# A change to a kernel

A Trainium2 kernel in Tile. Each change is traced through the code before it is run; then its result is given, and at the end why.

## The kernel

This version passes the check below. Parts that the changes do not touch are left out, as marked.

~~~python
import math
from contextlib import ExitStack
import numpy as np
import concourse.bass as bass
import concourse.tile as tile
from concourse import mybir
from concourse.bass import IndirectOffsetOnAxis, ds
from concourse.masks import make_identity
F32 = mybir.dt.float32
FR = mybir.dt.float32r
BF = mybir.dt.bfloat16
I32 = mybir.dt.int32
# ... lines 13 to 18 left out
T = 1024
E = 128
H = 512
NT = 8
NH = 4
# ... lines 24 to 29 left out
class Builder:
    def __init__(self, nc, tc, ctx, aps, nb, exact):
        self.nc, self.tc, self.aps, self.nb, self.exact = nc, tc, aps, nb, exact
# ... lines 33 to 37 left out
        self.mem = pool("mem", 1)
        self.dram = pool("dram", 1, space=DRAM)
        self.psum = pool("psum", 1, space=PSUM)
        self.rings = {"s": "012", "o": "3", "sl": "4", "ol": "5", "mP": "6", "mE": "7"}
# ... lines 42 to 57 left out
        self.st, self.wst, self.bst, self.xo = {}, {}, {}, {}
# ... lines 59 to 62 left out
    def t(self, tag, shape, dt=F32):
        return self.mem.tile(shape, dt, tag=tag, name=self.nm(tag.replace(".", "")))
    def s(self, tag, shape, dt=F32):
        tag = tag + self.lane
        return self.sm.tile(shape, dt, tag=tag, name=self.nm(tag))
    def dt(self, shape, name):
        n = self.nm("d" + name)
        return self.dram.tile(shape, F32, tag=n, name=n)
    def bank(self, ring, shape=(128, 512)):
        r = self.rings[ring]
        tag = "b" + r[self.ringn[ring] % len(r)]
        self.ringn[ring] += 1
        return self.psum.tile(list(shape), F32, tag=tag, name=self.nm(tag))
    def dma(self, out, in_):
        fix = lambda a: a.bitcast(F32) if a.dtype == FR else a
        self.nc.sync.dma_start(fix(out), fix(in_))
    def load(self, name, tag=None):
        ap = self.aps[name]
        t = self.t(tag or "c." + name, list(ap.shape))
        self.dma(t, ap)
        return t
# ... lines 84 to 95 left out
    def clear(self, x, eng=None):
        (eng or self.nc.vector).tensor_copy(x, self.zero[0 : x.shape[0]].broadcast_to(list(x.shape)))
# ... lines 98 to 117 left out
        st = self.s("bnst", [128, NH, 6])
# ... lines 119 to 171 left out
    def mm3(self, out, wh, wl, xh, xl):
        mm = self.nc.tensor.matmul
        mm(out, wh, xh, start=True, stop=False)
        mm(out, wl, xh, start=False, stop=False)
        mm(out, wh, xl, start=False, stop=True)
    def out_proj(self, b, h, oF, w, ring="mE"):
        p = self.bank(ring, (128, 4, 128))
        for i in range(4):
            self.nc.tensor.matmul(p[:, i], oF[:, 128 * i : 128 * i + 128], w, start=True, stop=True)
        x = self.xh(b, h)
        self.nc.vector.tensor_tensor(x, p, x, ALU.add)
# ... lines 183 to 244 left out
    def load_q(self, d, p, dm=None):
# ... lines 246 to 250 left out
        if i == 0:
            self.dma(self.qa[0:96, 0:2], src)
            if sh is not None:
                self.dma(self.qa[96:100, 0:2], sh)
        else:
            for s in range(2):
                self.dma(q[s][0:96], src[:, s])
                if sh is not None:
# ... lines 259 to 266 left out
    def absq(self, st, h, q, tag):
        a = self.t(tag, [128, H], FR)
        self.nc.vector.scalar_tensor_tensor(a, q, -1.0, q, ALU.mult, ALU.max)
        st["aq", h] = a
    def absmax(self, st, h, k, n):
        nc = self.nc
        if h == 0:
            st["km"] = self.s(f"km{n}", [n, 4])
        nc.vector.tensor_reduce(st["km"][:, 2 * h : 2 * h + 1], k, AX.X, ALU.max)
        nc.vector.tensor_reduce(st["km"][:, 2 * h + 1 : 2 * h + 2], k, AX.X, ALU.min)
        if h == 1:
            km, kn = self.s(f"ka{n}", [n, 1]), self.s(f"kb{n}", [n, 4])
            nc.vector.scalar_tensor_tensor(kn, st["km"], -1.0, st["km"], ALU.mult, ALU.max)
            nc.vector.tensor_reduce(km, kn, AX.X, ALU.max)
            return km
# ... lines 282 to 294 stand in the diff
        mx = self.t("M.oU", [128, 16, NT])
        for p in range(2):
            q = self.load_q(st["dq"], p)
            for s in range(2):
                g = 2 * s + p
                k = self.load_k(st["dk"][4 * g : 4 * g + 4])
                for c in range(4):
                    for t in range(NT):
                        m2 = self.s("m2", [128, 2])
                        for i in range(2):
                            ps = self.bank("s")
                            nc.tensor.matmul(ps, q[s][0:96, 128 * t : 128 * t + 128], k[c][0:96, H * i : H * i + H], start=True, stop=True)
                            nc.vector.tensor_reduce(m2[:, i : i + 1], ps, AX.X, ALU.max)
                        nc.vector.tensor_tensor(mx[:, 4 * g + c, t : t + 1], m2[:, 0:1], m2[:, 1:2], ALU.max)
        pt = self.bank("o", (128, 128))
        nc.tensor.transpose(pt, mx.rearrange("p h t -> p (h t)"), self.ident)
        m = self.t("M.nmx", [128, 128], FR)
        nc.vector.tensor_scalar(m, pt, -1.0, None, ALU.mult)
        st["dm"] = self.dt([16, T], "dm")
        self.dma(st["dm"].rearrange("h (t q) -> (h t) q", q=128), m)
    def wide(self, st, kof, qof, vof, causal, KR):
        nc = self.nc
        d = st["do"] = self.dt([8, 2, 2, 8, T], "do")
        for p in range(2):
            oU = self.t("M.oU", [128, T])
            kk = [kof(2 * s + p) for s in range(2)]
            qq = qof(p)
            for half in range(2):
                po = self.bank("o")
                ktiles = range(4 * half + 4) if causal else range(NT)
                units = [(s, j, c) for s in range(2) for j in ktiles for c in range(4)]
                es = {}
                offs = lambda j: max(0, 128 * (j - 4 * half)) if causal else 0
                def pv(s, j):
                    off = offs(j)
                    for c in range(4):
                        nc.tensor.matmul(
                            po[32 * c : 32 * c + 32, off:], vof(s, p, c, j), es.pop((s, j, c))[:, off:],
                            start=(s, j) == (0, 0), stop=(s, j) == (1, ktiles[-1]),
                            tile_position=(0, 32 * c), skip_group_check=True,
                        )
# ... lines 336 to 357 left out
    def wide_epi(self, st, b, wo, check):
        nc = self.nc
        d = st["do"]
        D = self.t("E.D", [128, 128])
        R = self.t("E.R", [128, 128])
        oG = self.t("E.oG", [128, T])
        Rb = self.t("E.Rb", [128, T])
        dr = self.dt([16, T], "dr")
        for p in range(2):
            self.dma(D[64 * p : 64 * p + 64], d[:, 1, p, 0].rearrange("cs (q n) -> cs q n", q=8))
        self.dma(oG, d[:, 0].rearrange("cs p x n -> cs (p x) n"))
        yield 5
        if check:
            self.range_check(D, R)
        nc.vector.reciprocal(R, D)
        for p in range(2):
            self.dma(dr.rearrange("(cs p) (q n) -> p cs q n", p=2, q=8)[p], R[64 * p : 64 * p + 64])
        yield 4
        self.dma(Rb, dr.rearrange("a (o n) -> a o n", o=1).broadcast_to([16, 8, T]))
        yield 5
        for h in range(2):
            s = slice(H * h, H * h + H)
            nc.vector.tensor_tensor(oG[:, s], oG[:, s], Rb[:, s], ALU.mult)
            self.out_proj(b, h, oG[:, s], wo)
            yield 2
    def range_check(self, D, g):
        n = D.shape[0]
        self.nc.gpsimd.tensor_scalar(g, D, DMIN, None, ALU.is_ge)
        self.nc.gpsimd.tensor_tensor(self.ok[0:n], self.ok[0:n], g, ALU.mult)
    def a_setup(self):
        nc = self.nc
        self.aaw = self.split("aa_w", ("AC.0", "AC.1"), "P.y")
        self.aa_wv = self.load("aa_wv", "AC.2")
        self.aa_bv = self.bcast("aa_bv", "AC.3")
# ... lines 392 to 402 stand in the diff
    def a_pro(self, b, h):
        nc = self.nc
        y = self.t("P.y", [128, NH, E])
        self.layernorm(self.xh(b, h), y)
# ... lines 407 to 409 left out
        kh = self.t("P.y", [128, H], FR)
        kl = self.t("P.lo", [128, H], FR)
        yT = self.t("P.uT", [128, H])
        nc.vector.tensor_copy(yT, p)
        nc.scalar.copy(kh, yT)
        nc.gpsimd.tensor_tensor(kl, yT, kh.bitcast(F32), ALU.subtract)
        yield 3
        pq = self.bank("mP")
        self.mm3(pq, *self.aaw, kh, kl)
        qh, ql = self.split_psum(pq, 128, ("P.u", "P.r1"), act=False)
        yield 3
        st = self.st.setdefault(b, {})
        st["dq"] = self.scratch((qh, qh, ql), 16, 8, "dq", T, st.get("dq"), H * h)
        st["dk"] = self.scratch((kh, kl, kh), 16, 8, "dk", T, st.get("dk"), H * h)
# ... lines 424 to 434 stand in the diff
            km = self.absmax(st, h, yT, 128)
            yield 2
            if h == 1:
                self.bound(st, km, "P.uT")
                yield 2
    def a_main(self, b):
# ... lines 441 to 447 stand in the diff
    def a_epi(self, b):
        return self.wide_epi(self.st[b], b, self.aa_wo, not self.exact)
    def fold(self, w, scale):
        self.nc.vector.tensor_scalar(w, w, scale, None, ALU.mult)
    def g_setup(self):
# ... lines 453 to 455 left out
        dn = self.load("ab_down", "P.y")
        up = self.load("ab_up", "P.uT")
        p = self.bank("mP", (128, 64))
        nc.tensor.matmul(p, dn, up, start=True, stop=True)
        nc.vector.tensor_copy(self.gw[:, 128:192], p)
        self.fold(self.gw, self.load("ab_n1"))
        self.gwo = self.load("ab_gwo")
        self.ropeg = (self.load("c_cosg"), self.load("c_sing"))
        self.vg = self.t("VG", [128, 2, NT, 4, 48])
# ... lines 465 to 468 left out
        self.lw = self.load("ab_lw")
        self.fold(self.lw, self.load("ab_n2"))
        self.lwo = self.load("ab_lwo")
        self.ropel = (self.load("c_cosl"), self.load("c_sinl"))
# ... lines 473 to 475 left out
    def qkv_rope(self, u, w, rope, h):
        nc = self.nc
        uT = self.t("P.uT", [128, H])
# ... lines 479 to 490 left out
        r1 = self.t("P.r1", [128, NH, 20, 8])
# ... lines 492 to 507 left out
    def g_pro(self, b, h):
# ... lines 509 to 513 left out
        st = self.st[b]
# ... lines 515 to 524 left out
        qh, ql = self.split_psum(self.transpose4(qk), 128, ("P.u", "P.lo"))
        st["dq"] = self.scratch((qh, qh, ql), 16, 8, "dq", T, st.get("dq"), H * h)
        yield 3
        kh, kl = self.split_psum(self.transpose4(qk, 128, 32), 32, ("P.k",))
        st["dk"] = self.scratch((kh, kl, kh), 4, 8, "dkg", T, st.get("dk"), H * h)
        yield 3
    def g_main(self, b):
        st = self.st[b]
        k = self.load_k(st["dk"], 1)
        vof = lambda s, p, c, j: self.vg[:, b % 2, j, c, 16 * s : 16 * s + 32]
        yield from self.wide(st, lambda g: k, lambda p: self.load_q(st["dq"], p), vof, True, 96)
    def g_epi(self, b):
        return self.wide_epi(self.st[b], b, self.gwo, False)
    def l_pro(self, b, h):
        nc = self.nc
        x1 = self.xh(b, h)
        st = self.wst.setdefault(("l", b), {"back": 32})
# ... lines 542 to 552 left out
        qh, ql = self.split_psum(self.transpose4(qk), 128, ("P.u", "P.lo"))
        yield 2
        pk = self.transpose4(qk, 128, 32)
        kh, kl = self.split_psum(pk, 32, ("P.k",), pad=(32, 0) if h == 0 else (0, 0))
        yield 2
        pv = self.transpose4(qkv, 160, 32)
        self.win_v(st, h, pv, 0, 32, None)
        self.win_scratch(st, h, qh, ql, kh, kl, 4)
# ... lines 561 to 576 stand in the diff
                q[0:64].rearrange("p g (m q) -> p (g m) q", q=64),
# ... lines 578 to 584 stand in the diff
            self.clear(k[64:128].rearrange("p c m k -> p (c m k)"))
            nc.vector.tensor_copy(
                k[0:64].rearrange("p c m k -> p (c m) k"), m.rearrange("p (o k) -> p o k", o=1).broadcast_to([64, 16, 96])
            )
# ... lines 589 to 597 stand in the diff
            nc.vector.memset(self.vT[32:48, a : a + 16], 0.0)
    def win_v(self, st, h, p, r, n, bias):
        nc = self.nc
        o = self.vT[r : r + n, st["back"] + H * h : st["back"] + H * h + H]
        if bias is None:
# ... lines 603 to 605 left out
    def win_scratch(self, st, h, qh, ql, kh, kl, nk):
        st["dq"] = self.scratch((qh, qh, ql), 16, 8, "dqw", T, st.get("dq"), H * h)
        st["dk"] = self.scratch((kh, kl, kh), nk, 8, "dkw", T + 32, st.get("dk"), 0 if h == 0 else st["back"] + H)
    def win_max(self, st, wk):
        nc = self.nc
        wq = self.wq
        mx = self.s("mxw", [64, 4, 4, 4])
        for pr in range(2):
            for g in range(4):
                for m in range(4):
                    ps = self.bank("sl", (128, 2, 96))
                    nc.tensor.matmul(ps[0:64], wq[pr][0:112, g, 64 * m : 64 * m + 64], wk[0:112, 2 * pr : 2 * pr + 2, m], start=True, stop=True)
                    nc.vector.tensor_reduce(mx[:, 2 * pr : 2 * pr + 2, g, m], ps[0:64], AX.X, ALU.max)
        pt = self.bank("sl", (64, 64))
        nc.tensor.transpose(pt, mx.rearrange("p c g m -> p (c g m)"), self.ident[0:64, 0:64])
        nm = self.s("nmw", [64, 64], FR)
        nc.vector.tensor_scalar(nm, pt, -1.0, None, ALU.mult)
        d = self.dt([64, 64], "dmw")
        self.dma(d, nm)
        for pr in range(2):
            self.dma(wq[pr][112:114], d.rearrange("(pr c g m) q -> pr c g (m q)", pr=2, c=2, g=4)[pr])
    def win_epi(self, b, half, wo, check):
        nc = self.nc
        D = self.t("L.D", [64, 128])
        R = self.t("L.R", [64, 128])
        oUf = self.oUw.rearrange("p g q n -> p (g q n)")
        self.dma(D, oUf.rearrange("(a x) n -> a x n", x=16)[:, 8])
        if check:
            self.range_check(D, R)
        nc.vector.reciprocal(R, D)
        dr = self.dt([8, 1024], "drw")
        self.dma(dr.rearrange("a (q n) -> (a q) n", q=8), R)
        self.dma(self.Rbw, dr.rearrange("a (o n) -> a o n", o=1).broadcast_to([8, 16, 1024]))
# ... lines 639 to 642 left out
            self.dma(d[:, :, c].rearrange("s x d n -> (s x) d n"), oUf[32 * c : 32 * c + 32])
        yield 0
        for s in range(2):
            self.dma(
# ... lines 647 to 676 stand in the diff
                nc.tensor.transpose(pv[0:96, m], self.vT[r : r + n, o : o + 96], self.ident[r : r + n, r : r + n])
            for s in range(2):
                src = pv[0:96, 2 * s : 2 * s + 2].rearrange("p m (j o d) -> p m j o d", o=1, d=8).broadcast_to([96, 2, nk, 4 // nk, 8])
# ... lines 680 to 714 stand in the diff
            )
            if q2 == 1:
                epi = self.win_epi(b, half, wo, shift and not self.exact)
                next(epi)
                yield 1
        yield 9
        for _ in epi:
# ... lines 722 to 724 left out
    def la_setup(self):
        self.lawq = self.split("la_wq", ("AC.0", "AC.1"), "L.m")
        self.lawkv = self.split("la_wkv", ("AC.2", "AC.3"), "L.m")
        self.lawo = self.load("la_wo", "AC.4")
        self.labo = self.bcast("la_bo", "AC.5")
        self.labq = self.load("la_bq")
        self.labkv = self.load("la_bkv")
        self.laex = self.load("c_laex")
        if self.exact:
            return
        self.bones = self.load("c_bones", "c.bones")
    def la_pro(self, b, h):
        nc = self.nc
        st = self.wst.setdefault(("a", b), {"back": 16})
# ... lines 739 to 746 left out
        qh = self.t("P.u", [128, H], FR)
        ql = self.t("P.r1", [128, H], FR)
        nc.scalar.activation(qh, p, AF.Identity, bias=self.labq)
        nc.vector.scalar_tensor_tensor(ql, p, self.labq, qh.bitcast(F32), ALU.add, ALU.subtract)
        yield 2
        if not self.exact:
            self.absq(st, h, qh.bitcast(F32), ("P.qkv", "P.uT")[h])
        p = self.bank("mP")
        self.mm3(p[0:48], *self.lawkv, yh, yl)
        kk = self.t("P.k", [80, H + 16], FR)
        kh, kl = kk[0:16], kk[64:80]
        o = 16 if h == 0 else 0
        for k in (kh, kl):
            self.clear(k[:, 0:16] if h == 0 else k[:, H : H + 16])
        nc.scalar.activation(kh[:, o : o + H], p[0:16], AF.Identity, bias=self.labkv[0:16])
        nc.vector.scalar_tensor_tensor(kl[:, o : o + H], p[0:16], self.labkv[0:16], kh[:, o : o + H].bitcast(F32), ALU.add, ALU.subtract)
        self.win_v(st, h, p, 32, 16, self.labkv[32:48])
        yield 3
        self.win_scratch(st, h, qh, ql, kh, kl, 2)
        if not self.exact:
            km = self.absmax(st, h, kh[:, o : o + H].bitcast(F32), 16)
            if h == 1:
                pk = self.bank("mP", (128, 1))
                nc.tensor.matmul(pk, self.laex, km, start=True, stop=True)
                self.bound(st, pk, "P.y")
# ... lines 772 to 774 left out
    def lb_setup(self):
        nc = self.nc
        self.lbw = self.load("lb_w", "c.gw")
        self.lbwo = self.load("lb_wo", "c.ab_gwo")
        self.ropeb = (self.load("c_cosb", "c.ab_lwo"), self.load("c_sinb", "c.ab_lw"))
        dirs = self.bcast("lb_dirs")
        hs = self.bcast("lb_hs")
# ... lines 782 to 796 stand in the diff
                self.dma(self.ks[i][96 + j % 2 : 97 + j % 2, j], self.one[:, 0:4])
        f32 = self.t("L16", [128, 4096])
        self.vb = [f32[:, 1024 * i : 1024 * i + 1024].rearrange("p (t j x) -> p t j x", t=NT, j=4) for i in range(2)]
        nc.gpsimd.memset(f32[:, 0:2048], 0.0)
        for v in self.vb:
            nc.vector.memset(v[:, :, :, 16:17], 1.0)
        self.oUb = f32[:, 2048:3072].rearrange("p (a w n) -> p a w n", a=2, w=2)
        self.oFb = f32[:, 3072:3584]
        self.Rbb = f32[:, 3584:4096]
# ... lines 806 to 811 stand in the diff
        for v in self.vsink:
            nc.vector.tensor_copy(v[:, :, 16:17], self.sinkmask[:, :, 0:1])
        self.identb = self.t("c.identb", [128, 128], BF)
        nc.vector.tensor_copy(self.identb, self.ident)
        mt = self.t("F.w1h", [128, 2, 256])
        self.dma(mt, self.aps["c_maskt"])
        r2 = lambda a: a.rearrange("p (o q) -> p o q", o=1).broadcast_to([128, 2, a.shape[1]])
# ... lines 819 to 835 left out
    def lb_pro(self, b, h):
# ... lines 837 to 840 left out
        uT = self.t("P.uT", [128, H])
# ... lines 842 to 844 left out
        for t2 in range(2):
            p = self.bank("mP", (128, 2, 256))
            for i in range(2):
                t = 2 * t2 + i
                nc.tensor.matmul(p[:, i], uT[:, 128 * t : 128 * t + 128], self.lbw, start=True, stop=True)
# ... lines 850 to 852 left out
        bc = lambda a: a[:, 4 * h : 4 * h + 4].rearrange("p t (o d) -> p t o d", o=1).broadcast_to([128, NH, 12, a.shape[2]])
        r1 = self.t("P.r1", [128, NH, 12, 16])
        r2 = self.t("P.u", [128, NH, 12, 16])
        c, s = self.ropeb
        nc.vector.tensor_tensor(r1, x, bc(c), ALU.mult)
        nc.gpsimd.tensor_tensor(r2[:, :, :, 0:8], x[:, :, :, 8:16], bc(s[:, :, 0:8]), ALU.mult)
        nc.gpsimd.tensor_tensor(r2[:, :, :, 8:16], x[:, :, :, 0:8], bc(s[:, :, 8:16]), ALU.mult)
        nc.vector.tensor_tensor(r1, r1, r2, ALU.add)
        yield 3
        q = r1[:, :, 0:8]
        bh = lambda a: a.rearrange("p (o h) d -> p o h d", o=1).broadcast_to([128, NH, 8, 3])
# ... lines 864 to 867 left out
        nc.gpsimd.tensor_tensor(
            t3, bh(self.hdirs), qd.rearrange("p (t h o) -> p t h o", h=8, o=1).broadcast_to([128, NH, 8, 3]), ALU.mult
# ... lines 870 to 872 left out
        yield 3
        st = self.bst.setdefault(b, {})
        nc.gpsimd.tensor_copy(self.vb[b % 2][:, 4 * h : 4 * h + 4, :, 0:16], qkv[:, :, 192:256].rearrange("p t (j d) -> p t j d", d=16))
        qk = r1.rearrange("p t h d -> p t (h d)")
# ... lines 877 to 884 stand in the diff
            nc.tensor.matmul(p[0:32], self.sinksel, qkv[:, 0, 192:256], start=True, stop=True)
            pj = p[0:32].rearrange("p (j o d) -> p j o d", o=1, d=16).broadcast_to([32, 4, 2, 16])
            nc.vector.tensor_tensor(
                vs.rearrange("p (j r) x -> p j r x", r=2)[:, :, :, 0:16], pj, self.sinkmask.rearrange("p (j r) x -> p j r x", r=2), ALU.mult
            )
            for j in range(4):
                self.dma(ks[48 * (j % 2) : 48 * (j % 2) + 48, j], st["dk"][j].rearrange("i d n -> (i d) n")[:, 0:4])
            for jp in range(2):
                for r in range(2):
                    for jj in range(2):
                        o = 4 * (4 * jp + 2 * jj + r)
                        nc.gpsimd.tensor_copy(kk[:, 2 * jp + r, o : o + 4], ks[:, 2 * jp + jj].bitcast(F32))
        yield 3
    def lb_quarter(self, b, qt):
        nc = self.nc
        st = self.bst[b]
        q, k, ks = self.qb[qt % 2], self.kb[qt % 2], self.ks[b % 2]
        self.dma(q[0:96], st["dq"].rearrange("(a jj) i d n -> (jj i d) a n", jj=2)[:, :, 256 * qt : 256 * qt + 256])
        lo = max(0, 256 * qt - 128)
# ... lines 904 to 910 stand in the diff
            k0 = 128 if t == 0 else 128 * ti
            n = 128 * ti + 256 - k0
            mk = self.mkq[0 if t == 1 else 1][:, :, 256 - n : 256]
            for a in range(4):
                ps = self.bank("sl", (128, 2, 256))
                qs = q[0:96, a, 128 * ti : 128 * ti + 128]
                nc.tensor.matmul(ps[:, :, 0:n], qs, k[0:96, 2 * (a // 2) : 2 * (a // 2) + 2, k0 : k0 + n], start=True, stop=False, skip_group_check=True)
                nc.tensor.matmul(ps[:, :, 0:n], self.identb, mk, start=False, stop=True, skip_group_check=True)
                nc.vector.tensor_reduce(mx[:, a, :, ti], ps[:, :, 0:n], AX.X, ALU.max)
                yield 1.3
            if qt > 0:
                ps = self.bank("sl", (128, 4, 2, 4))
                for a in range(4):
                    nc.tensor.matmul(ps[:, a], q[0:96, a, 128 * ti : 128 * ti + 128], ks[0:96, 2 * (a // 2) : 2 * (a // 2) + 2], start=True, stop=True)
# ... lines 925 to 927 left out
        pt = self.bank("sl", (16, 128))
        nc.tensor.transpose(pt, mx.rearrange("p a j t -> p (a j t)"), self.ident)
        nm = self.t("L.R", [16, 128], FR)
# ... lines 931 to 935 left out
    def lb_main(self, b, qt):
        nc = self.nc
        R = 98
        q, k, v = self.qb[qt % 2], self.kb[qt % 2], self.vb[b % 2]
        vs, kk = self.vsink[b % 2], self.ksink[b % 2]
        po = self.bank("ol", (128, 2, 256))
        mm = nc.tensor.matmul
        kw = dict(skip_group_check=True)
        if qt > 0:
# ... lines 945 to 947 left out
            es = self.es[qt % 2]
# ... lines 949 to 951 left out
        def pv(jp, w):
            for jj in range(2):
                e = es_.pop((jp, jj, w))
                for r in range(2):
                    j, c = 2 * jp + jj, 2 * jj + r
                    o = po[32 * c : 32 * c + 32, jp]
                    tp = dict(tile_position=(0, 32 * c), **kw)
                    last = qt == 0
                    if w == 0:
                        mm(o, v[:, 2 * qt, j], e[:, r], start=jp == 0, stop=False, **tp)
                    else:
                        if qt > 0:
                            mm(o[:, 0:128], v[:, 2 * qt - 1, j], e[:, 0, 128 * r : 128 * r + 128], start=False, stop=False, **tp)
                        mm(o[:, 128:256], v[:, 2 * qt + 1, j], e[:, 1, 128 * r : 128 * r + 128], start=False, stop=last, **tp)
            if w == 1 and qt > 0:
                mm(po[:, jp], vs[:, 4 * jp : 4 * jp + 4].rearrange("p c x -> p (c x)"), es, start=False, stop=True, **kw)
        for i, (jp, jj, w) in enumerate(units):
# ... lines 969 to 972 left out
            qq = q[0:R, 2 * jp : 2 * jp + 2]
            if w == 0:
                mm(ps, k[0:R, j, 128:256], qq, start=True, stop=False, **kw)
                mm(ps, self.identb, self.mka[0 if qt == 0 else 1], start=False, stop=True, **kw)
                nc.scalar.activation(e, ps, AF.Exp)
            else:
                lo = 0 if qt > 0 else 1
                pr = lambda x: ps[:, x].rearrange("p (r q) -> p r q", r=2)
                if qt > 0:
                    mm(pr(0), k[0:R, j, 0:128], qq[:, :, 0:128], start=True, stop=False, **kw)
                mm(pr(1), k[0:R, j, 256:384], qq[:, :, 128:256], start=qt == 0, stop=False, **kw)
                mm(ps[:, lo:2], self.identb, self.mkb[:, lo:2].rearrange("p w r q -> p w (r q)"), start=False, stop=True, **kw)
                nc.scalar.activation(e[:, lo:2], ps[:, lo:2], AF.Exp)
            es_[jp, jj, w] = e
            if i % 2 == 1 and i >= 3:
                jp_, _, w_ = units[i - 2]
                pv(jp_, w_)
            yield 1.6
        pv(*units[-1][0::2])
        nc.vector.tensor_copy(self.oUb[:, :, qt % 2], po)
        yield 1
    def lb_epi(self, b, h):
        nc = self.nc
        d = self.dt([4, 32, 2, H], "dob")
        D = self.t("L.D", [32, 128])
        R = self.t("L.R", [32, 128])
        Rb, oF = self.Rbb, self.oFb
        self.dma(d.rearrange("c x a n -> (c x) (a n)"), self.oUb.rearrange("p a w n -> p (a w n)"))
# ... lines 1001 to 1006 stand in the diff
        for jp in range(2):
# ... lines 1008 to 1014 stand in the diff
        for qt in range(4):
            if qt < 3:
                yield from self.lb_quarter(b, qt + 1)
            yield from self.lb_main(b, qt)
            if epi is not None:
                for _ in epi:
                    pass
                epi = None
            if qt % 2:
                epi = self.lb_epi(b, qt // 2)
                next(epi)
        yield 12
        for _ in epi:
            pass
    def moe_init(self, nbg):
        z = self.t("vT", [128, E])
        self.nc.vector.memset(z, 0.0)
        n = 2 * NT * nbg + 7
        self.Xs = []
        for i in range(2):
            X = self.dt([n, 128, E], "Xs")
            for a in range(0, n, 13):
                k = min(13, n - a)
                self.dma(X[a : a + k].rearrange("a p e -> p a e"), z.rearrange("p (o e) -> p o e", o=1).broadcast_to([128, k, E]))
# ... lines 1039 to 1044 stand in the diff
        self.gate = self.t("c.gate", [128, 128])
        nc.vector.memset(self.gate, 0.0)
        self.dma(self.gate[:, 0:8], self.aps["mo_gate"])
        self.fold(self.gate[:, 0:8], rmsw)
        self.tri = self.bcast("c_tri")
        below = self.load("c_below", "R.xt")
# ... lines 1051 to 1054 left out
        self.slot = self.load("c_slot")
        cut = lambda t, w, n, at=0: [t[:, at + w * i : at + w * i + w] for i in range(n)]
        m = self.t("M.oU", [128, 1024])
# ... lines 1058 to 1060 left out
        self.hm = cut(m, 384, 2) + [self.t("R.hm", [128, 384])]
        self.mxt = cut(m, 128, 2, 768) + [self.t("R.xt", [128, 128])]
        m = self.t("E.Rb", [128, 1024])
        self.mth = cut(m, 352, 2)
        self.mg = cut(m, 128, 2, 704) + cut(self.t("R.g", [128, 256]), 128, 2)
# ... lines 1066 to 1070 left out
        for n, th, tl in (("mo_w1", "K0a", "K1a"), ("mo_w2", "K2a", "Qa")):
            hl = [self.t(x, [128, 3072], FR) for x in (th, tl)]
# ... lines 1073 to 1099 left out
    def moe_pro(self, st, b, h):
# ... lines 1101 to 1112 left out
        uT = self.t("P.uT", [128, H])
# ... lines 1114 to 1121 left out
    def moe_route(self, st):
# ... lines 1123 to 1128 left out
        for a in range(0, N, 8):
            l = lg[:, a : a + 8]
            n = l.shape[1]
            A = l.rearrange("p t (o e) -> p t o e", o=1).broadcast_to([128, n, 8, 8])
# ... lines 1133 to 1176 left out
        e0, e1 = mk("e0", [128, 9]), mk("e1", [128, 9])
# ... lines 1178 to 1196 left out
        M = st["M"]
# ... lines 1198 to 1224 left out
    def moe_tiles(self, st):
        nc = self.nc
        M = st["M"]
# ... lines 1228 to 1239 left out
        def s2(i):
            xh, xl = xs.pop(i)
            pp = []
# ... lines 1243 to 1293 left out
        self.S = S
        self.tasks = {}
    def add(self, name, lane, deps, gen):
        self.tasks[name] = (lane, [d for d in deps if d in self.tasks], gen)
# ... lines 1298 to 1330 left out
def once(f):
    def g():
        r = f()
        if r is not None:
            yield from r
        yield 1
    return g
def network(S, nb, blocks):
    P = Plan(S)
    R = range(nb)
# ... lines 1341 to 1345 left out
    mains = []
# ... lines 1347 to 1352 left out
    for i, blk in enumerate(blocks):
# ... lines 1354 to 1365 left out
        elif blk == "ffn":
            if "ffn" not in have:
                P.add("ffn_setup", "E", [], once(S.ffn_setup))
            for b in R:
                P.add(f"ffn{k}{b}", "E", ["ffn_setup"] + x[b], lambda b=b, a=bool(i > 2): both(S.ffn, b, a))
                x[b] = [f"ffn{k}{b}"]
                ffns.append(f"ffn{k}{b}")
        elif blk == "attn_b":
            P.add("g_setup", "P", [], once(S.g_setup))
            P.add("g_ring", "M", list(mains), once(S.g_ring))
            P.add("win_setup", "L", list(mains), once(S.win_setup))
            have.add("win")
            for b in R:
                d = [f"g_main{b - 2}"] if b > 1 else []
                P.add(f"g_pro{b}", "P", ["g_setup"] + x[b] + d, lambda b=b: both(S.g_pro, b))
                P.add(f"g_main{b}", "M", [f"g_pro{b}", "g_ring", "wide_setup"], lambda b=b: S.g_main(b))
                P.add(f"g_epi{b}", "E", [f"g_main{b}"], lambda b=b: S.g_epi(b))
                lp = [f"l_main{b - 1}"] if b else []
                P.add(f"l_pro{b}", "P", [f"g_epi{b}", "win_setup"] + lp, lambda b=b: both(S.l_pro, b))
                P.add(f"l_main{b}", "L", [f"l_pro{b}"], lambda b=b: S.l_main(b))
                x[b] = [f"l_main{b}"]
                mains.append(f"g_main{b}")
                lanes_l.append(f"l_main{b}")
        elif blk == "l1a":
            if "win" not in have:
                P.add("win_setup", "L", [], once(S.win_setup))
            ep = [f"a_epi{b}" for b in R] + [f"a_pro{b}" for b in R]
            P.add("la_setup", "L", ep + ["win_setup"], once(S.la_setup))
            for b in R:
                lp = [f"la_main{b - 1}"] if b else []
                P.add(f"la_pro{b}", "P", ["la_setup"] + x[b] + lp, lambda b=b: both(S.la_pro, b))
                P.add(f"la_main{b}", "L", [f"la_pro{b}"], lambda b=b: S.la_main(b))
                x[b] = [f"la_main{b}"]
# ... lines 1399 to 1404 stand in the diff
                key = (k, g)
                n = f"moe{k}{g}"
                S_new = lambda key=key, bs=bs: S.moe_new(key, bs)
                P.add(n + "new", "S", ["moe_setup"] + prev_scatter, once(S_new))
                pros = []
                for b in bs:
                    P.add(f"{n}pro{b}", "P", [n + "new"] + x[b], lambda b=b, key=key: both(lambda b, h: S.moe_pro(S.mst[key], b, h), b))
                    pros.append(f"{n}pro{b}")
                P.add(n + "route", "S", pros, lambda key=key: S.moe_route(S.mst[key]))
                P.add(n + "scatter", "S", [n + "route"], lambda key=key: S.moe_scatter(S.mst[key]))
                P.add(n + "tiles", "M", [n + "scatter"], lambda key=key: S.moe_tiles(S.mst[key]))
                P.add(n + "combine", "S", [n + "tiles"], lambda key=key, last=last: S.moe_combine(S.mst[key], last))
# ... lines 1417 to 1419 left out
        elif blk == "l1b":
            P.add("lb_setup", "L", lanes_l + ffns, once(S.lb_setup))
            for b in R:
                d = [f"lb_main{b - 2}"] if b > 1 else []
                P.add(f"lb_pro{b}", "P", ["lb_setup"] + x[b] + d, lambda b=b: both(S.lb_pro, b))
                P.add(f"lb_main{b}", "L", [f"lb_pro{b}"], lambda b=b: S.lb_all(b))
                x[b] = [f"lb_main{b}"]
        have.add(blk)
    if blocks[-1] != "moe":
        for b in R:
            P.add(f"store{b}", "E", x[b], once(lambda b=b: [S.store(b, h) for h in range(2)] and None))
# ... lines 1431 to 1443 left out
def constants():
# ... lines 1445 to 1449 left out
    q, k = np.arange(64)[:, None], np.arange(96)[None, :]
    d = q + 32 - k
    a["c_maskl"] = np.where((d >= 0) & (d < 32), np.float32(0), neg)
    d = k - 16 - q
    a["c_maska"] = np.where((d >= -16) & (d < 16), np.float32(0), neg)
    sel = np.zeros((128, 32), np.float32)
    smask = np.zeros((32, 8, 16), np.float32)
# ... lines 1457 to 1461 left out
    q = np.arange(128)[:, None]
    k = np.arange(256)[None, :] - 128
    ok = (k <= q) & (q - k <= 127)
    a["c_maskb"] = np.where(np.stack([ok | (k < -124), ok], axis=1), np.float32(0), neg)
    r, c = np.arange(128)[:, None], np.arange(256)[None, :]
    wm = lambda first: np.where((c >= r) & ((c - r <= 127) | (first & (r < 4))), np.float32(0), neg)
    a["c_maskt"] = np.stack([wm(True), wm(False)], axis=1)
    a["c_tri"] = (np.arange(8)[None, :] < np.arange(8)[:, None]).astype(np.float32).reshape(64)
    a["c_below"] = (np.arange(128)[:, None] < np.arange(128)[None, :]).astype(np.float32)
    a["c_slot"] = np.arange(56, dtype=np.float32)[None, :]
    a["c_bones"] = (np.arange(128)[:, None] // 8 == np.arange(16)[None, :]).astype(np.float32)
    ex = np.zeros((16, 128), np.float32)
    for g in range(4):
        for c in range(4):
# ... lines 1476 to 1481 stand in the diff
    blk = np.zeros((128, 128), np.float32)
    w = f("L0_attn_a_w_att_val")
    for h in range(16):
        blk[8 * h : 8 * h + 8, 8 * h : 8 * h + 8] = w[h]
    gcd = lambda w: w.reshape(w.shape[:-1] + (4, 4, 8)).swapaxes(-3, -2).reshape(w.shape)
    kv = np.zeros((128, 48), np.float32)
    kv[:, 0:16], kv[:, 32:48] = f("L1_attn_a_Wk"), f("L1_attn_a_Wv")
    bkv = np.zeros((48, 1), np.float32)
    bkv[0:16, 0], bkv[32:48, 0] = f("L1_attn_a_bk"), f("L1_attn_a_bv")
    w3 = np.zeros((8, 384, 128), np.float32)
    w3[:, 0:352] = f("L1_ffn_W3").transpose(0, 2, 1)
    hb = lambda x: x.reshape((2, 2, 2) + x.shape[1:]).swapaxes(1, 2).reshape(x.shape)
    a = {
        "x": f("L0_attn_a_x"),
        "aa_w": blk,
        "aa_wv": f("L0_attn_a_wv_w").T,
        "aa_bv": f("L0_attn_a_wv_b"),
        "aa_wo": f("L0_attn_a_out_w").T.reshape(2, 2, 4, 8, 128).transpose(2, 0, 1, 3, 4).reshape(128, 128),
        "aa_bo": f("L0_attn_a_out_b"),
        "ffn_w1": f("L0_ffn_W1"),
        "ffn_b1": f("L0_ffn_b1").reshape(4, 128).T,
# ... lines 1503 to 1507 left out
        "ab_down": f("L0_attn_b_g_kv_down").T,
        "ab_up": np.concatenate([f("L0_attn_b_g_k_up"), f("L0_attn_b_g_v_up")], axis=1),
# ... lines 1510 to 1530 left out
def program(nc, aps, nb, blocks, exact=False):
# ... lines 1532 to 1546 left out
~~~

## The check

Each version is built for the chip and then run in the instruction-level simulator with its race detector on. The run must end, and the outputs must be finite and agree with the reference within bounds. A version can fail by a data race, a semaphore race, a deadlock, NaN or inf, wrong values, a read of memory that it has not written, or a refusal by the build. The simulator fills memory that was never written with NaN and refuses most reads of bytes that still belong to an earlier tile. Tile gives a tile its slot at its first write; tiles of one tag take their slots in the order in which the code first writes them, while other ready work may be reordered; a deadlock over slots is found when the kernel is built.

## Change 1, to the kernel above

~~~diff
--- before.py
+++ after.py
@@ -282,13 +282,15 @@
     def bound(self, st, km, tag):
         nc = self.nc
         A = self.s("A", [128, 16], FR)
+        n = self.bones.shape[1]
+        A = A[:, 0:n]
         nc.vector.tensor_scalar(A, self.bones, km, None, ALU.mult)
-        st["dm"] = self.dt([16, T], "dm")
+        st["dm"] = self.dt([n, T], "dm")
         for h in range(2):
             p = self.bank("mP")
-            nc.tensor.matmul(p[0:16], A, st["aq", h], start=True, stop=True)
-            m = self.t(tag, [16, H], FR)
-            nc.vector.tensor_scalar(m, p[0:16], -1.0, None, ALU.mult)
+            nc.tensor.matmul(p[0:n], A, st["aq", h], start=True, stop=True)
+            m = self.t(tag, [n, H], FR)
+            nc.vector.tensor_scalar(m, p[0:n], -1.0, None, ALU.mult)
             self.dma(st["dm"][:, H * h : H * h + H], m)
     def wide_max(self, st):
         nc = self.nc
@@ -392,11 +394,12 @@
         self.aa_wo = self.load("aa_wo", "AC.4")
         self.aa_bo = self.bcast("aa_bo", "AC.5")
         self.bones = self.load("c_bones", "c.bones")
-        self.va = self.t("V24", [128, 2 * NT, 8, 48])
-        for i in range(2):
-            nc.gpsimd.memset(self.va[:, NT * i : NT * i + NT], 0.0)
-        nc.vector.memset(self.va[:, :, :, 8:9], 1.0)
-        nc.vector.memset(self.va[:, :, :, 40:41], 1.0)
+        va = [self.t(x, [128, n, 8, 48]) for x, n in (("Va", NT), ("Vb", 6), ("Vc", 2))]
+        for x in va:
+            nc.gpsimd.memset(x, 0.0)
+            for i in (8, 40):
+                nc.vector.memset(x[:, :, :, i : i + 1], 1.0)
+        self.va = lambda b, j: va[0][:, j] if b % 2 == 0 else va[1][:, j] if j < 6 else va[2][:, j - 6]
     def a_ring(self):
         t = self.t("L16", [128, 8, 512])
         self.er = [t[:, i] for i in range(8)]
@@ -424,11 +427,12 @@
         pv = self.bank("mP", (128, 4, 128))
         for i in range(4):
             nc.tensor.matmul(pv[:, i], yT[:, 128 * i : 128 * i + 128], self.aa_wv, start=True, stop=True)
-        v = self.va[:, NT * (b % 2) + 4 * h : NT * (b % 2) + 4 * h + 4]
-        bv = self.aa_bv.rearrange("p (o s qc d) -> p o s qc d", o=1, s=2, qc=8).broadcast_to([128, 4, 2, 8, 8])
-        pp = pv.rearrange("p i (s qc d) -> p i s qc d", s=2, qc=8)
-        for s in range(2):
-            nc.vector.tensor_tensor(v[:, :, :, 32 * s : 32 * s + 8], pp[:, :, s], bv[:, :, s], ALU.add)
+        bv = self.aa_bv.rearrange("p (s qc d) -> p s qc d", s=2, qc=8)
+        for i in range(4):
+            v = self.va(b, 4 * h + i)
+            pp = pv[:, i].rearrange("p (s qc d) -> p s qc d", s=2, qc=8)
+            for s in range(2):
+                nc.vector.tensor_tensor(v[:, :, 32 * s : 32 * s + 8], pp[:, s], bv[:, s], ALU.add)
         yield 3
         if not self.exact:
             self.absq(st, h, qh.bitcast(F32), ("P.qkv", "P.k")[h])
@@ -441,7 +445,7 @@
         st = self.st[b]
         if self.exact:
             self.wide_max(st)
-        vof = lambda s, p, c, j: self.va[:, NT * (b % 2) + j, 4 * p + c, 16 * s : 16 * s + 32]
+        vof = lambda s, p, c, j: self.va(b, j)[:, 4 * p + c, 16 * s : 16 * s + 32]
         yield from self.wide(
             st, lambda g: self.load_k(st["dk"][4 * g : 4 * g + 4]), lambda p: self.load_q(st["dq"], p, st["dm"]), vof, False, 100
         )
@@ -561,16 +565,17 @@
         yield 3
     def win_setup(self):
         nc = self.nc
-        fr = self.t("V24", [128, 5408], FR)
+        fr = self.t("Vb", [128, 2048], FR)
         self.wq = [fr[:, 1024 * i : 1024 * i + 1024].rearrange("p (g q) -> p g q", g=4) for i in range(2)]
+        fr = self.t("Va", [128, 3072], FR)
         self.wk = {}
         f32 = self.t("L16", [128, 4096])
         self.oUw = f32[:, 0:1024].rearrange("p (g q n) -> p g q n", g=4, q=2)
         self.Rbw = f32[:, 1024:2048]
-        self.oFw = f32[:, 2048:2560]
-        self.wv = f32[0:96, 2560:3072].rearrange("p (m c x) -> p m c x", m=4, c=4)
-        self.ew = [f32[:, 3072 + 512 * i : 3584 + 512 * i] for i in range(2)]
-        self.ewn = 0
+        self.oFw = f32[:, 1024:1536]
+        self.wv = [x[0:96].rearrange("p (m c x) -> p m c x", m=4, c=4) for x in (f32[:, 2048:2560], self.t("Vc", [128, 512]))]
+        self.ew = [f32[:, 2560 + 512 * i : 3072 + 512 * i] for i in range(3)]
+        self.ewn = self.wvn = 0
         for q in self.wq:
             self.clear(q[64:128].rearrange("p g q -> p (g q)"))
             nc.vector.tensor_copy(
@@ -578,7 +583,7 @@
                 self.ident[0:64, 0:64].rearrange("p (o q) -> p o q", o=1).broadcast_to([64, 16, 64]),
             )
         for i, (n, mask) in enumerate((("l", "c_maskl"), ("a", "c_maska"))):
-            k = fr[:, 2048 + 1536 * i : 3584 + 1536 * i].rearrange("p (c m k) -> p c m k", c=4, m=4)
+            k = fr[:, 1536 * i : 1536 * i + 1536].rearrange("p (c m k) -> p c m k", c=4, m=4)
             self.wk[n] = k
             m = self.t("L.m", [64, 96])
             self.dma(m, self.aps[mask])
@@ -589,9 +594,10 @@
             if n == "a":
                 for c in range(4):
                     self.dma(k[112 + c % 2 : 113 + c % 2, c], self.one[:, 0:384].rearrange("p (m k) -> p m k", m=4))
-        nc.vector.memset(self.wv, 0.0)
-        nc.vector.memset(self.wv[:, 0:2, :, 8:9], 1.0)
-        nc.vector.memset(self.wv[:, 2:4, :, 24:25], 1.0)
+        for wv in self.wv:
+            nc.vector.memset(wv, 0.0)
+            nc.vector.memset(wv[:, 0:2, :, 8:9], 1.0)
+            nc.vector.memset(wv[:, 2:4, :, 24:25], 1.0)
         self.vT = self.t("vT", [64, T + 32])
         nc.vector.memset(self.vT[0:32, 0:32], 0.0)
         for a in (0, T + 16):
@@ -647,30 +653,27 @@
                 self.oFw.rearrange("p (q s n) -> p s q n", q=2, s=2)[:, s],
                 d[s, 0].rearrange("c d (g q n) -> (c d g) q n", g=4, q=2),
             )
-        self.out_proj(b, half, self.oFw, wo, "sl")
+        self.out_proj(b, half, self.oFw, wo)
     def win_main(self, b, kind, scale, wo, edge, shift):
         nc = self.nc
         st = self.wst[kind, b]
         nk = st["dk"].shape[0]
-        wq, wk, wv = self.wq, self.wk[kind], self.wv
+        wq, wk = self.wq, self.wk[kind]
         WR = 114 if shift else 112
         r, n = (0, 32) if kind == "l" else (32, 16)
-        epi = None
-        for qt in range(4):
-            half, q2 = qt // 2, qt % 2
-            dq = st["dq"].rearrange("(g pr c) i d n -> pr (c i d) g n", g=4, pr=2)
-            for pr in range(2):
-                self.dma(wq[pr][64:112], dq[pr][:, :, 256 * qt : 256 * qt + 256])
-            for c in range(4):
+        dq = st["dq"].rearrange("(g pr c) i d n -> pr (c i d) g n", g=4, pr=2)
+        dm = st["dm"].rearrange("(g pr c) n -> pr c g n", g=4, pr=2) if shift and not self.exact else None
+        def load(qt, pr):
+            self.dma(wq[pr][64:112], dq[pr][:, :, 256 * qt : 256 * qt + 256])
+            for c in (2 * pr, 2 * pr + 1):
                 src = st["dk"][c * nk // 4].rearrange("i d n -> (i d) n")
                 win = bass.AP(src.tensor, src.offset + 256 * qt, [list(src.ap[0]), [64, 4], [1, 96]])
                 self.dma(wk[64 + 24 * (c % 2) : 88 + 24 * (c % 2), c], win)
-            if shift and self.exact:
-                self.win_max(st, wk)
-            elif shift:
-                dm = st["dm"].rearrange("(g pr c) n -> pr c g n", g=4, pr=2)
-                for pr in range(2):
-                    self.dma(wq[pr][112:114], dm[pr][:, :, 256 * qt : 256 * qt + 256])
+            if dm is not None:
+                self.dma(wq[pr][112:114], dm[pr][:, :, 256 * qt : 256 * qt + 256])
+        def values(qt):
+            wv = self.wv[self.wvn % 2]
+            self.wvn += 1
             pv = self.bank("sl", (128, 4, n))
             for m in range(4):
                 o = 256 * qt + 64 * m
@@ -680,35 +683,52 @@
                 dst = wv[:, 2 * s : 2 * s + 2, :, 16 * s : 16 * s + 8].rearrange("p m (j o) d -> p m j o d", j=nk)
                 for i in range(2):
                     nc.vector.tensor_copy(dst[:, i], src[:, i])
-            yield 5
+            return wv
+        def pv(po, wv, pr, mm, s, e):
+            for i in range(2):
+                c = 2 * pr + i
+                nc.tensor.matmul(
+                    po[32 * c : 32 * c + 32, 256 * mm : 256 * mm + 256], wv[:, 2 * s + mm, c, :], e[0:96, 256 * i : 256 * i + 256],
+                    start=(mm, s) == (0, 0), stop=(mm, s) == (1, 1), tile_position=(0, 32 * c), skip_group_check=True,
+                )
+        epi = None
+        for pr in range(2):
+            load(0, pr)
+        wv = values(0)
+        yield 5
+        for qt in range(4):
+            half, q2 = qt // 2, qt % 2
+            if shift and self.exact:
+                self.win_max(st, wk)
             po = self.bank("ol")
-            for mm in range(2):
-                for s in range(2):
-                    m = 2 * s + mm
-                    es = []
-                    for pr in range(2):
+            late = None
+            for pr in range(2):
+                for mm in range(2):
+                    for s in range(2):
+                        m = 2 * s + mm
                         ps = self.bank("sl")
                         for i in range(2):
                             nc.tensor.matmul(
                                 ps[0:96, 256 * i : 256 * i + 256].rearrange("p (g q) -> p g q", g=4),
                                 wk[0:WR, 2 * pr + i, m], wq[pr][0:WR, :, 64 * m : 64 * m + 64], start=True, stop=True,
                             )
-                        e = self.ew[self.ewn % 2]
+                        e = self.ew[self.ewn % 3]
                         self.ewn += 1
                         nc.scalar.activation(e[0:96], ps[0:96], AF.Exp, scale=scale)
                         if edge and qt == 0 and m == 0:
                             nc.gpsimd.memset(e[0:32], 0.0)
-                        es.append(e)
-                    for c in range(4):
-                        nc.tensor.matmul(
-                            po[32 * c : 32 * c + 32, 256 * mm : 256 * mm + 256], wv[:, m, c, :],
-                            es[c // 2][0:96, 256 * (c % 2) : 256 * (c % 2) + 256],
-                            start=(mm, s) == (0, 0), stop=(mm, s) == (1, 1), tile_position=(0, 32 * c), skip_group_check=True,
-                        )
-                    yield 2.5
+                        if late is not None:
+                            pv(po, wv, *late)
+                        late = (pr, mm, s, e)
+                        yield 1.2
+                if qt < 3:
+                    load(qt + 1, pr)
+            nwv = values(qt + 1) if qt < 3 else None
+            pv(po, wv, *late)
+            wv = nwv
             if epi is not None and q2 == 0:
                 for _ in epi:
-                    yield 3
+                    yield 1
                 epi = None
             nc.vector.tensor_copy(
                 self.oUw[:, :, q2].rearrange("p g (m q) -> p m g q", q=64), po.rearrange("p (m g q) -> p m g q", m=2, g=4)
@@ -782,15 +802,17 @@
         self.dirs = dirs.rearrange("p (h d) -> p h d", d=3)
         self.hdirs = self.t("c.hdirs", [128, 8, 3])
         nc.vector.tensor_tensor(self.hdirs, self.dirs, hs.rearrange("p (h o) -> p h o", o=1).broadcast_to([128, 8, 3]), ALU.mult)
-        fr = self.t("V24", [128, 5408], FR)
-        kb = fr[:, 0:3072]
+        kb = self.t("Va", [128, 3072], FR)
+        fr = self.t("Vb", [128, 2304], FR)
+        ks = self.t("c.ks", [128, 32], FR)
         self.kb = [kb[:, 1536 * i : 1536 * i + 1536].rearrange("p (j k) -> p j k", j=4) for i in range(2)]
-        self.qb = [fr[:, 3072 + 1024 * i : 4096 + 1024 * i].rearrange("p (a q) -> p a q", a=4) for i in range(2)]
-        self.ks = [fr[:, 5120 + 16 * i : 5136 + 16 * i].rearrange("p (j s) -> p j s", j=4) for i in range(2)]
-        self.ksink = [fr[:, 5152 + 128 * i : 5280 + 128 * i].rearrange("p (a x) -> p a x", a=4) for i in range(2)]
+        self.qb = [fr[:, 1024 * i : 1024 * i + 1024].rearrange("p (a q) -> p a q", a=4) for i in range(2)]
+        self.ks = [ks[:, 16 * i : 16 * i + 16].rearrange("p (j s) -> p j s", j=4) for i in range(2)]
+        self.ksink = [fr[:, 2048 + 128 * i : 2176 + 128 * i].rearrange("p (a x) -> p a x", a=4) for i in range(2)]
         self.clear(kb[:, 0:1536])
         self.clear(kb[:, 1536:3072], nc.gpsimd)
-        self.clear(fr[:, 5120:5408])
+        self.clear(fr[:, 2048:2304])
+        self.clear(ks)
         for i in range(2):
             for j in range(4):
                 self.dma(self.kb[i][96 + j % 2 : 97 + j % 2, j], self.one[:, 0:384])
@@ -806,6 +828,9 @@
         sk = self.t("vT", [32, 1024])
         self.vsink = [sk[:, 256 * i : 256 * i + 256].rearrange("p (h x) -> p h x", h=8) for i in range(2)]
         self.es = [sk[:, 512 + 256 * i : 768 + 256 * i] for i in range(2)]
+        if not self.exact:
+            self.lbex = self.load("c_lbex", "c.c_laex")
+            self.bones = self.load("c_bones16", "c.bones")
         self.sinkmask = self.load("c_sinkmask")
         self.sinksel = self.load("c_sinksel")
         nc.vector.memset(sk[:, 0:512], 0.0)
@@ -877,8 +902,16 @@
         qh, ql = self.split_psum(self.transpose4(qk), 128, ("P.u", "P.lo"))
         st["dq"] = self.scratch((qh, qh, ql), 8, 16, "dqb", T, st.get("dq"), H * h)
         yield 3
+        if not self.exact:
+            self.absq(st, h, qh.bitcast(F32), ("P.r1", "P.uT")[h])
         kh, kl = self.split_psum(self.transpose4(qk, 128, 64), 64, ("P.k",))
         st["dk"] = self.scratch((kh, kl, kh), 4, 16, "dkb", T, st.get("dk"), H * h)
+        if not self.exact:
+            km = self.absmax(st, h, kh.bitcast(F32), 64)
+            if h == 1:
+                pk = self.bank("mP", (128, 1))
+                nc.tensor.matmul(pk, self.lbex, km, start=True, stop=True)
+                self.bound(st, pk, "P.y")
         if h == 0:
             vs, ks, kk = self.vsink[b % 2], self.ks[b % 2], self.ksink[b % 2]
             p = self.bank("mP", (128, 64))
@@ -904,7 +937,11 @@
         n = 256 * qt + 256 - lo
         for j in range(4):
             self.dma(k[48 * (j % 2) : 48 * (j % 2) + 48, j, 384 - n : 384], st["dk"][j].rearrange("i d n -> (i d) n")[:, lo : lo + n])
-        yield 5
+        if not self.exact:
+            self.dma(q[96:98], st["dm"].rearrange("(a jj) n -> jj a n", jj=2)[:, :, 256 * qt : 256 * qt + 256])
+        yield 1
+        if not self.exact:
+            return
         mx = self.s("mxb", [128, 4, 2, 2])
         for ti in range(2):
             t = 2 * qt + ti
@@ -1001,6 +1038,8 @@
         self.dma(D, d[:, 16].rearrange("c a (q n) -> c (a q) n", n=128))
         for jp in range(2):
             self.dma(oF[64 * jp : 64 * jp + 64], d[:, 0:16, jp])
+        if not self.exact:
+            self.range_check(D, R)
         nc.vector.reciprocal(R, D)
         dr = self.dt([4, 2, H], "drb")
         self.dma(dr.rearrange("c a (q n) -> (c a q) n", n=128), R)
@@ -1008,7 +1047,7 @@
             self.dma(Rb[64 * jp : 64 * jp + 64], dr[:, jp].rearrange("c (o n) -> c o n", o=1).broadcast_to([4, 16, H]))
         yield 0
         nc.vector.tensor_tensor(oF, oF, Rb, ALU.mult)
-        self.out_proj(b, h, oF, self.lbwo, "sl")
+        self.out_proj(b, h, oF, self.lbwo)
     def lb_all(self, b):
         epi = None
         yield from self.lb_quarter(b, 0)
@@ -1039,6 +1078,8 @@
             self.Xs.append(X)
         self.mn = 0
         self.mst = {}
+    def late_rings(self):
+        self.rings.update(s="01", sl="42")
     def moe_setup(self):
         nc = self.nc
         rmsw = self.load("mo_rms")
@@ -1399,6 +1440,7 @@
                 lanes_l.append(f"la_main{b}")
         elif blk == "moe":
             if "moe" not in have:
+                P.add("late_rings", "M", ["moe_init"] + mains, once(S.late_rings))
                 P.add("moe_setup", "S", ["moe_init"] + mains + [f"l_pro{b}" for b in R], once(S.moe_setup))
             have.add("moe")
             for g, bs in enumerate(groups):
@@ -1476,6 +1518,14 @@
             for d in range(8):
                 ex[8 * (c // 2) + d, 32 * g + 8 * c + d] = 1.0
     a["c_laex"] = ex
+    a["c_bones16"] = (np.arange(128)[:, None] // 16 == np.arange(8)[None, :]).astype(np.float32)
+    ex = np.zeros((64, 128), np.float32)
+    for jp in range(2):
+        for q in range(2):
+            for j in range(2):
+                for d in range(16):
+                    ex[32 * jp + 16 * j + d, 64 * jp + 32 * q + 16 * j + d] = 1.0
+    a["c_lbex"] = ex
     return a
 def layout(i):
     f = lambda n: np.asarray(i[n])
~~~

### Trace

1. The hunks in order.
 - `bound`: width n taken from `self.bones.shape[1]`; `A`, `dm`, `p[0:n]` and `m` become n wide.
 - `a_setup`, `a_pro`, `a_main`: tag V24 becomes Va, Vb, Vc, read through `self.va(b, j)`.
 - `win_setup`: wq in Vb, wk in Va, a second wv in Vc, three ew slots in L16.
 - `win_epi` and `lb_epi`: `out_proj` moves from ring sl to mE (b7).
 - `win_main`: loads and values one qt ahead, pr outermost, pv one unit late.
 - `lb_setup`: kb in Va, qb and ksink in Vb, ks in a new tag c.ks, `lbex` in c.c_laex, 8-wide bones in c.bones.
 - `lb_pro`: `absq`, `absmax` and `bound` added.
 - `lb_quarter`: loads dm into q[96:98] and returns early when not exact.
 - `lb_epi`: `range_check` added.
 - `late_rings`: s becomes "01", sl becomes "42". Two constants added.

2. V24 split. Va is 8·8·48 = 3072 floats, Vb 6·384 = 2304, Vc 2·384 = 768. The sum is 6144, equal to the old 16·384. win_setup takes 2·1024 = 2048 of Vb, 2·1536 = 3072 of Va and 512 of Vc; lb_setup takes 3072 of Va and 2048 + 256 = 2304 of Vb. All requests fit, and the only growth is c.ks at 128 bytes per partition. For b odd, j = 5 lands in Vb[5] and j = 7 in Vc[1], within bounds.

3. L16 in win_setup: oUw 0–1024, Rbw 1024–2048, oFw 1024–1536, wv 2048–2560, ew 2560–4096 in three slots. oFw now overlaps Rbw. Does that lose reciprocals? Both are views of one tile, so Tile orders the accesses in code order. Rbw's consumer sits in left-out lines 639–642, before the oFw load, so that point rests on those lines.

4. win_main accumulation. For pr = 0 the quadrants are c = 0, 1. The (mm, s) order is (0,0), (0,1), (1,0), (1,1); `start=(mm, s) == (0, 0)` clears the bits of bank b5 in quadrant c only. The Trainium skill's PSUM page gives the zero region as the bank times the quadrants written. The (1,0) matmul then finds clear bits in columns 256–511 and overwrites; (1,1) adds. pr = 1 does the same in quadrants 2, 3. The last `late` of pr = 0 is issued in pr = 1's first unit, before that unit replaces it. The sums are complete.

5. win_main prefetch. `load(qt + 1, pr)` overwrites wq[pr] and wk columns 2·pr, 2·pr+1 after all score matmuls of that pr are issued in code, so it is an ordinary write after read on tracked tiles. `values(qt+1)` fills the other wv: qt = 0 uses wv[0], qt = 1 uses wv[1]. The last trip skips both. ew has three slots and at most two are pending. This holds.

6. New operands of lb's bound. `matmul(pk, self.lbex, km)` has lhsT [64,128] and rhs [64,1], so pk is [128,1]. `A[:, 0:8]` gives p[0:8], and dm is [8, T]. In lb_quarter, `(a jj) n -> jj a n` gives [2, 4, 256] for q[96:98], which is [2, 4, 256]. The main path reads R = 98 rows, all of them written. self.bones is rewritten in lb_setup only after lanes_l, so every la_pro is past. `range_check(D, R)` uses [32,128] SBUF operands on GpSimd, which is legal.

7. Life of `st["aq", h]`. `absq` does `a = self.t(tag, [128, H], FR)` in `self.mem = pool("mem", 1)`, so each tag has one slot. The tile written at h = 0 is read only inside `bound`, which runs under `if h == 1`. Is its tag free in between?
 - a_pro: ("P.qkv", "P.k"). The printed h = 1 lines use P.y, P.lo, P.uT, P.u and P.r1; none is P.qkv.
 - la_pro: ("P.qkv", "P.uT"). The printed lines use P.u, P.r1, P.k and, through `bound`, P.y; P.qkv is untouched there.
 - lb_pro: `("P.r1", "P.uT")[h]`. At h = 0 the tile goes into P.r1. Yet lb_pro opens each half with `r1 = self.t("P.r1", [128, NH, 12, 16])`, and at h = 1 writes it by `nc.vector.tensor_tensor(r1, x, bc(c), ALU.mult)`.

8. At h = 0 alone: aq0 takes P.r1 while `transpose4(qk, 128, 64)`, after it in code, still reads r1. That transpose does not need aq0, so reordering can let it go first and aq0 then gets the slot. This half alone has no cycle.

9. At h = 1, following the waits: r1(h=1) needs the single P.r1 slot, so it needs aq0 released. aq0's last reader is `nc.tensor.matmul(p[0:n], A, st["aq", h], ...)` for loop index 0 of bound. That needs A, from `tensor_scalar(A, self.bones, km, ...)` with km = pk. pk is the product of lbex and absmax's km, which reduces kh of h = 1 into `st["km"][:, 2:4]`. kh(h=1) comes from `transpose4(qk, 128, 64)`, and qk is `r1.rearrange(...)`, that is r1(h=1). The chain closes on itself.

10. Can order or the hidden lines break it? No reordering helps, since every link is data or slot ownership. `both` is left out, but its uses pass b, and `absmax` makes `st["km"]` at h == 0 and reads it whole at h == 1, with shared P tags and `st.get("dq")` continuing, so h = 0 runs first. The branch is taken when `not self.exact`, and `program` defaults to `exact=False`. lb_pro is reached through block l1b.

11. Remaining places. The b7 sharing with ffn and the b2 sharing through late_rings depend partly on left-out lines; out_proj has no yield between its matmuls and its add, and late_rings waits for mains. No fault shows in the printed part.

12. Weighing: data races are ordered by Tile, and the shapes agree. The P.r1 reuse in lb_pro is certain on every schedule and is met at build, before any simulation. The forecast is a slot deadlock: the second half's r1 would wait for aq0, and aq0 for the second half's keys.

Verdict before the run: it deadlocks (chance of passing: 4 in 100).

### Result

The version deadlocked.

~~~text
DeadlockException: Deadlock detected!
Tile Re0_4676_23781 (needed by I-23783, InstMemset from kernel.py::1219) is waiting for a slot of tag 'R.e0' of pool 'mem' (bufs=1); all of that tag's slots are held by Re0_4425_22036.
Tile Pr1_3840_18424 (needed by I-18426, InstTensorTensor from kernel.py::882) is waiting for a slot of tag 'P.r1' of pool 'mem' (bufs=1); all of that tag's slots are held by Pr1_3823_18307.
Tile b3_4046_19688 (needed by I-19689, InstMatmult from kernel.py::1276) is waiting for a slot of tag 'b3' of pool 'psum' (bufs=1); all of that tag's slots are held by b3_4043_19662.
If the tiles on a line above must be live at the same time, raise bufs= for their tag or give some of them another tag.
  line 1594, in kernel: program(nc, aps, B, ["attn_a", "ffn", "attn_b", "ffn", "l1a", "moe", "l1b", "moe"])
  line 1582, in program: with tile.TileContext(nc) as tc:
~~~

## Trying a fix

Steps 7 to 9 found this fault. In the message, `Pr1_3840_18424` is the second half's `r1`, wanted at kernel.py::882, and `Pr1_3823_18307` is the first half's `absq` tile. The repair needs a tag that the second half never claims before `bound`; `Vc` is idle in l1b's printed lines. The R.e0 and b3 lines are likely consequences.

~~~diff
--- before.py
+++ after.py
@@ -904,5 +904,5 @@
         yield 3
         if not self.exact:
-            self.absq(st, h, qh.bitcast(F32), ("P.r1", "P.uT")[h])
+            self.absq(st, h, qh.bitcast(F32), ("Vc", "P.uT")[h])
         kh, kl = self.split_psum(self.transpose4(qk, 128, 64), 64, ("P.k",))
         st["dk"] = self.scratch((kh, kl, kh), 4, 16, "dkb", T, st.get("dk"), H * h)
~~~

The second half's `r1` then waits only for the first half's last read of `r1`, so the cycle is gone. `Vc` holds 768 floats and 512 are asked; its last printed user, the second `wv`, ends before `lb_setup`, and each next batch waits only for the previous `bound`. The remaining risk is a separate cycle behind the b3 or R.e0 line, through left-out users of the shared banks, or a wrong value in the new lb bound, which has never run. Chance of passing: 77 in 100.

The patched version produced NaN or inf.

~~~text
NonfiniteError: LR_3967_19199 has 3455 nonfinite elements, 84.3505859375%
~~~

### A second try, on top of the first

The deadlock is gone, and a numerical fault that it hid now shows. The message counts 3455 nonfinite elements at 84.35%, so `LR_3967_19199` has 4096: the [32, 128] `R` of `lb_epi`, written by `nc.vector.reciprocal(R, D)`. `D` itself was not reported, so infinities from zeros in `D` are likely. `D` sums `exp(score - bound)`. The row and head order of `c_lbex`, `c_bones16` and `q[96:98]` agrees with `dq` and `dk`, so a wrong pairing is unlikely. The bound adds, over 16 dims, |q| times the largest |k| of all T keys, even those outside the window; the exponentials likely underflow. The setting lines are `bound` in `lb_pro` and the early return in `lb_quarter`. `range_check` only records this. The shift must follow the maximum of the visible scores, as `mx` does; a looser factor promises nothing, so only lb's bound is withdrawn.

~~~diff
--- before.py
+++ after.py
@@ -829,7 +829,4 @@
         self.vsink = [sk[:, 256 * i : 256 * i + 256].rearrange("p (h x) -> p h x", h=8) for i in range(2)]
         self.es = [sk[:, 512 + 256 * i : 768 + 256 * i] for i in range(2)]
-        if not self.exact:
-            self.lbex = self.load("c_lbex", "c.c_laex")
-            self.bones = self.load("c_bones16", "c.bones")
         self.sinkmask = self.load("c_sinkmask")
         self.sinksel = self.load("c_sinksel")
@@ -903,14 +900,6 @@
         st["dq"] = self.scratch((qh, qh, ql), 8, 16, "dqb", T, st.get("dq"), H * h)
         yield 3
-        if not self.exact:
-            self.absq(st, h, qh.bitcast(F32), ("Vc", "P.uT")[h])
         kh, kl = self.split_psum(self.transpose4(qk, 128, 64), 64, ("P.k",))
         st["dk"] = self.scratch((kh, kl, kh), 4, 16, "dkb", T, st.get("dk"), H * h)
-        if not self.exact:
-            km = self.absmax(st, h, kh.bitcast(F32), 64)
-            if h == 1:
-                pk = self.bank("mP", (128, 1))
-                nc.tensor.matmul(pk, self.lbex, km, start=True, stop=True)
-                self.bound(st, pk, "P.y")
         if h == 0:
             vs, ks, kk = self.vsink[b % 2], self.ks[b % 2], self.ksink[b % 2]
@@ -938,9 +927,5 @@
         for j in range(4):
             self.dma(k[48 * (j % 2) : 48 * (j % 2) + 48, j, 384 - n : 384], st["dk"][j].rearrange("i d n -> (i d) n")[:, lo : lo + n])
-        if not self.exact:
-            self.dma(q[96:98], st["dm"].rearrange("(a jj) n -> jj a n", jj=2)[:, :, 256 * qt : 256 * qt + 256])
-        yield 1
-        if not self.exact:
-            return
+        yield 5
         mx = self.s("mxb", [128, 4, 2, 2])
         for ti in range(2):
@@ -1519,12 +1504,4 @@
                 ex[8 * (c // 2) + d, 32 * g + 8 * c + d] = 1.0
     a["c_laex"] = ex
-    a["c_bones16"] = (np.arange(128)[:, None] // 16 == np.arange(8)[None, :]).astype(np.float32)
-    ex = np.zeros((64, 128), np.float32)
-    for jp in range(2):
-        for q in range(2):
-            for j in range(2):
-                for d in range(16):
-                    ex[32 * jp + 16 * j + d, 64 * jp + 32 * q + 16 * j + d] = 1.0
-    a["c_lbex"] = ex
     return a
 def layout(i):
~~~

With the measured maximum, the largest visible score of each row gives an exponential near 1, so `D` cannot be zero. The maximum path stood in the passing kernel, and its q[96:98] write is likely in left-out lines. New here is that it runs with ring `sl` as b4 and b2 and with the split `Va` and `Vb`. The space does not grow. The run had already got past the window blocks, so a remaining fault would lie in the last blocks or the final comparison. Chance of passing: 85 in 100.

The patched version passed the check.

The run confirms that the patched version passes in the simulator; it was not run on a chip. The patch ends both failures by taking lb's bound out, and the kept tile of the first try goes with it. Underflow as the source of the nonfinite values stays likely, since no run printed `D`, and no hunk was tested alone. "The shift must follow the maximum" is too strong: la keeps its bound and passes. The q[96:98] write was guessed at left-out lines. That `range_check` "only records" a small `D` also rests on left-out lines, since no printed line outside `range_check` reads `self.ok`.

## Why change 1 failed

Two rules decide the case. From the code and the first message: with `self.mem = pool("mem", 1)` a tag has one slot, held until its tile's last reader, so a tile kept from h = 0 for `bound` at h = 1 needs a tag that h = 1 does not write on the way to `bound`. Moving it to `Vc` ended the deadlock, which bears this out; the other two waits went with it, so they were likely work stalled behind it.

The second rule is numerical. A shift that is an upper bound of the scores stops overflow, but it may lie so far above them that every exponential of a row becomes zero; the row sum is then zero and `nc.vector.reciprocal(R, D)` gives infinity. That the lb bound did this is likely: its matching of rows and heads agrees, and the run passed once the measured maximum was back.

Before the change, the printed lines of lb_pro kept the DRAM tiles `st["dq"]` and `st["dk"]` across its halves and no tile of `self.mem` that one half had itself taken, and lb_quarter always took the shift from `mx`, the largest visible score.

On a chip. The build stops while the instructions are being ordered, so no program exists and nothing reaches a chip.

The trace in hindsight. The forecast was right about the deadlock. Steps 7 and 9 decided it: the tag of aq0, then the chain from `bound` back to r1 of h = 1.

Step 2 is false in "the only growth is c.ks". `absmax(st, h, kh.bitcast(F32), 64)` also asks for the tags `km64`, `ka64` and `kb64`, 4 + 1 + 4 = 9 floats or 36 bytes a partition for one slot of each, before padding; the other printed calls use 128 and 16. Nothing in the finding depends on it.

Step 6 checked the shapes of lb's bound and not how far it lies above the scores, and step 11 saw no fault in the printed part. The first try's run, past the deadlock, then gave infinities or NaN in an `L.R` tile, so the trace missed a second fault, which likely lay there.

Step 10 took the h = 0 then h = 1 order although `both` is left out, and steps 3 and 11 leaned on left-out lines. The message settles the P.r1 wait, and its `program` call passes no `exact`. The patched version keeps the V24 split, the win_main reordering and late_rings, and it passes, so the doubts of steps 3 and 11 are closed for the check.

To carry over. When a change keeps a tile from one half for use in a later half, and its tag has one slot, check whether the later half writes that tag again before the kept tile's last reader, and whether that reader depends on the new write. When it also replaces a measured maximum by a bound, check how far the bound can lie above the scores.
